# A change to a kernel

A Trainium2 kernel in raw Bass. Each change is traced through the code before it is run; then its result is given, and at the end why.

## The inputs

From the reference program:

~~~python
kernel_name = 'mk_perceiver_d1_seqx_r4_7192e1'
~~~

The reference program's inputs, by name, type and shape:

~~~text
x: float32 [8, 64, 256]
ctx_1024: float32 [8, 1601, 256]
L0_xattn_Wq: float32 [256, 256]
L0_xattn_bq: float32 [256]
L0_xattn_Wk: float32 [256, 256]
L0_xattn_bk: float32 [256]
L0_xattn_Wv: float32 [256, 256]
L0_xattn_bv: float32 [256]
L0_xattn_Wo: float32 [256, 256]
L0_xattn_bo: float32 [256]
L0_attn_Wq: float32 [256, 256]
L0_attn_bq: float32 [256]
L0_attn_Wk: float32 [256, 256]
L0_attn_bk: float32 [256]
L0_attn_Wv: float32 [256, 256]
L0_attn_bv: float32 [256]
L0_ffn_centroids: float32 [8, 256]
L0_ffn_routing_bias: float32 [8]
L0_ffn_Wfc_r: float32 [8, 1024, 256]
L0_ffn_Wproj_r: float32 [8, 256, 1024]
L0_ffn_Wfc_sh: float32 [2, 1024, 256]
L0_ffn_Wproj_sh: float32 [2, 256, 1024]
~~~

## The kernel

This version passes the check below. Parts that the changes do not touch are left out, as marked.

~~~python
from contextlib import ExitStack
import concourse.bass as bass
from concourse import mybir
ALU = mybir.AluOpType
ACT = mybir.ActivationFunctionType
AX_X = mybir.AxisListType.X
F32 = mybir.dt.float32
F32R = mybir.dt.float32r
U32 = mybir.dt.uint32
P = 128
D = 256
C = D // P
B, SQ, KV = 8, 64, 1601
T = B // 2
N = B * SQ
F = 1024
J = F // P
SHARED, ROUTED, TOP = 2, 8, 2
KT = -(-KV // P)
KREM = KV - (KT - 1) * P
BANK = 512
SCH = -(-KV // BANK)
TG = -(-KT // 4)
STEP_W = C * P + D
EPS = 1e-5
SCALE = 1.0 / 16.0
# ... lines 27 to 32 left out
HALF = N // 2
UNITS = 2 * SHARED * J
TAIL = 2
XWQT, XWKT, XWVT, XWO, AWQ, AWK, AWVT = range(7)
XBQ, XBK, XBV, ABQ, ABK, CENT = range(6)
NCOLS = CENT + ROUTED
WARM = 10
def scols(ch):
    return slice(ch * BANK, min(KV, (ch + 1) * BANK))
def plan():
# ... lines 43 to 45 left out
    for t in range(T - 1):
        c, late = t - 1, t - 2
        order += [("T", t, 0), *having(late, "probT"), ("T", t, 1), *having(c, "mixT"), ("T", t, 2),
                  *having(late, "z"), ("T", t, 3), *having(c, "proj"), *having(late, "norm3"), *having(c, "norm2")]
        if t == 0:
            order += [("bias_folds", ), ("W", t, 0, 4)]
# ... lines 52 to 58 stand in the diff
              ("W", t, 2, 4), ("split", 1), ("split", 2), ("split", 3), ("split", 4), ("W", t, 4, 8), ("xn2T", c),
              ("W", t, 8, 9), ("xn3T", late), ("W", t, 9, 12), ("split", 5), ("xl", late), ("W", t, 12, KT),
              ("tq", c), ("v", c), ("mixT", t), ("sc", c), ("hid", 0), ("split", 6), ("proj", t), ("route", 0),
              ("hid", 1), ("route", 1), ("split", 7), ("norm2", t), ("split", 8), ("split", 9), ("exp2", c),
# ... lines 63 to 81 left out
def build(nc, x_d, ctx_d, ctx_rest_d, ctxT_start_d, ctxT_rest_d, squares_d, cols_d, rows_d, experts_d, out_d, slot_x_d, results_d):
    with ExitStack() as whole:
        def sb(name, shape, dt=F32, stack=whole):
            return stack.enter_context(nc.sbuf_tensor(name, shape, dt))
        def sem(name):
            return whole.enter_context(nc.semaphore(name))
        ident = sb("ident", [P, P])
        mask = sb("mask", [P, P])
        neghalf = sb("neghalf", [P, T])
        tri = sb("tri", [P, P], F32R)
        ones_r = sb("ones_r", [P, P], F32R)
        ones = sb("ones", [P, P])
# ... lines 94 to 97 left out
        cols = sb("cols", [P, C, NCOLS])
        rows = sb("rows", [P, 2 * D + ROUTED])
        vecs = sb("vecs", [P, 2 * C])
        xs = sb("xs", [P, T, D])
        xn = sb("xn", [P, T, D + 2])
        xT = sb("xT", [P, C, N])
        xh = sb("xh", [P, C, N], F32R)
        xl = sb("xl", [P, C, N], F32R)
        cq = sb("cq", [P, T])
        stats = sb("stats", [P, T, 6])
        mv = sb("mv", [P, T, 2])
        veps = sb("veps", [P, T])
        rstd = sb("rstd", [P, T])
        cmax = sb("cmax", [P, SCH])
        small = sb("small", [P, 8])
        nb = sb("nb", [P, 1])
        lsum = sb("lsum", [P, 2, SCH])
        linv = sb("linv", [P, 2])
        c2 = sb("c2", [P, 1])
# ... lines 117 to 122 stand in the diff
        idx8 = sb("idx8", [P, T, 8], U32)
        idxf = sb("idxf", [P, T, TOP])
        hot = sb("hot", [P, TOP, T, ROUTED])
        gat = sb("gat", [P, TOP, T, ROUTED])
        chosen = sb("chosen", [P, T, ROUTED], F32R)
        before = sb("before", [P, T + 1, ROUTED], F32R)
# ... lines 129 to 132 left out
        after = sb("after", [P, OVER, ROUTED])
# ... lines 134 to 148 left out
        with ExitStack() as phase1:
# ... lines 150 to 155 left out
            squares = sb("squares", [P, 7, C, D + 1], F32, phase1)
            aq = sb("aq", [P, C, D], F32, phase1)
            wvo = sb("wvo", [P, C, D], F32, phase1)
            a2 = sb("a2", [P, C, D], F32, phase1)
            bcast = sb("bcast", [P, 3, C, P], F32, phase1)
            wrow = sb("wrow", [P, 2, D + 1], F32, phase1)
            product = sb("product", [P, D], F32, phase1)
            qT = sb("qT", [P, C, N], F32, phase1)
            prob = sb("prob", [P, KV], F32, phase1)
            probT = sb("probT", [P, KT, P], F32, phase1)
            mix = sb("mix", [P, D], F32, phase1)
            mixT = sb("mixT", [P, C, P], F32, phase1)
            xn2T = sb("xn2T", [P, C, P], F32, phase1)
            tq = sb("tq", [P, C, P], F32, phase1)
            v2 = sb("v2", [P, D], F32, phase1)
            prob2 = sb("prob2", [P, P], F32, phase1)
            prob2T = sb("prob2T", [P, P], F32, phase1)
            sm = sb("sm", [P, P], F32, phase1)
# ... lines 174 to 198 left out
        token_no = sb("token_no", [P, N])
        places = sb("places", [P, DIRECT, N], F32R)
        xrow = sb("xrow", [P, RING, D + 2])
        second = sb("second", [P, T, D + 2])
        psum = whole.enter_context(nc.psum_tensor("psum", [P, 8 * BANK], F32))
        def bank(b, lo=0, n=BANK):
            return psum[:, b * BANK + lo:b * BANK + lo + n]
        PT = 4
        PO = 6
        CHAIN = 7
        def chain_bank(t):
# ... lines 210 to 217 stand in the diff
        ring_in = [sem(f"ring{b}_in") for b in range(RING)]
        xrow_in = [sem(f"xrow{b}_in") for b in range(RING)]
        consts = sem("consts")
        pool_own, dve_own = sem("pool_own"), sem("dve_own")
        bcast_ready, warm_ready = sem("bcast_ready"), sem("warm_ready")
        fold_ps, fold_act, fold_dve = sem("fold_ps"), sem("fold_act"), sem("fold_dve")
        var_ready, rstd_ready = sem("var_ready"), sem("rstd_ready")
        xn1_ready, xT_ps, xT_sb, q_ps, q_sb = (
            sem("xn1_ready"), sem("xT_ps"), sem("xT_sb"), sem("q_ps"), sem("q_sb"))
        scores_ps, nb_ready, exp_done = sem("scores_ps"), sem("nb_ready"), sem("exp_done")
        probT_ps, probT_act, probT_dve = sem("probT_ps"), sem("probT_act"), sem("probT_dve")
        pv_ps, mix_ready, mixT_ps, mixT_sb = sem("pv_ps"), sem("mix_ready"), sem("mixT_ps"), sem("mixT_sb")
        proj_ps, x1_ready, xn2_ready, xn2T_ps, xn2T_sb = (
            sem("proj_ps"), sem("x1_ready"), sem("xn2_ready"), sem("xn2T_ps"), sem("xn2T_sb"))
        tq_ps, tq_sb, c2_sb = sem("tq_ps"), sem("tq_sb"), sem("c2_sb")
        sc2_ps, sm_ready, nb2_ready, prob2_ready = (
            sem("sc2_ps"), sem("sm_ready"), sem("nb2_ready"), sem("prob2_ready"))
        v_ps, v_sb, prob2T_ps, prob2T_sb = sem("v_ps"), sem("v_sb"), sem("prob2T_ps"), sem("prob2T_sb")
        z_ps, x2_ready, xn3_ready, xn3T_ps, xn3T_sb = (
            sem("z_ps"), sem("x2_ready"), sem("xn3_ready"), sem("xn3T_ps"), sem("xn3T_sb"))
        xh_ready, xl_ready = sem("xh_ready"), sem("xl_ready")
        route_ps, rz_ready, sig_ready, gap_ready, tanh_done = (
            sem("route_ps"), sem("rz_ready"), sem("sig_ready"), sem("gap_ready"), sem("tanh_done"))
        chosen_ready, rank_ps, expert_ready, rows_of_ready = (
            sem("chosen_ready"), sem("rank_ps"), sem("expert_ready"), sem("rows_of_ready"))
        slots_zeroed, scattered, second_ready, notes_ready, noted = (
            sem("slots_zeroed"), sem("scattered"), sem("second_ready"), sem("notes_ready"), sem("noted"))
        whi_ready, wlo_ready = sem("whi_ready"), sem("wlo_ready")
        hidden_ps, gelu_done, hhi_ready, hlo_ready = (
            sem("hidden_ps"), sem("gelu_done"), sem("hhi_ready"), sem("hlo_ready"))
        down_ps = sem("down_ps")
        results_zeroed, places_ready, combined_ps = sem("results_zeroed"), sem("places_ready"), sem("combined_ps")
        last_hi_ready, last_lo_ready = sem("last_hi_ready"), sem("last_lo_ready")
        xrowT_ps, xrowT_sb, slot_hidden_ps, slot_gelu = (
            sem("xrowT_ps"), sem("xrowT_sb"), sem("slot_hidden_ps"), sem("slot_gelu"))
        slot_down_ps, y_rows_ready, y_rows_out = (
            sem("slot_down_ps"), sem("y_rows_ready"), sem("y_rows_out"))
        slot_hhi_ready, slot_hlo_ready, dhi_ready, dlo_ready = (
            sem("slot_hhi_ready"), sem("slot_hlo_ready"), sem("dhi_ready"), sem("dlo_ready"))
        picked_in = [sem(f"picked{k}_in") for k in range(TOP)]
        y_ready, y_out = sem("y_ready"), sem("y_out")
        x3_ready = sem("x3_ready")
        H_BANKS, TAIL_BANKS = (0, 1, 4), (7, 5)
        SHARED_BANK = 2
# ... lines 262 to 268 stand in the diff
            return H_BANKS[n % LEAD] if n < UNITS - TAIL else TAIL_BANKS[n - (UNITS - TAIL)]
# ... lines 270 to 277 stand in the diff
                for half, part in enumerate((ctxT_start_d, ctxT_rest_d)):
                    sp.dma_start(ctxT[t % 2][half][:, :, :, :], part[t]).then_inc(ctxT_in[t % 2][half], 16)
            def load_ctx(t):
                if t >= 2:
                    sp.wait_ge(pv_ps, t - 1)
                sp.dma_start(ctx[t % 2][:, :, 0:KT - 1, :], ctx_d[t]).then_inc(ctx_in[t % 2], 16)
                sp.dma_start(ctx[t % 2][0:KREM, :, KT - 1, :], ctx_rest_d[t]).then_inc(ctx_rest_in[t % 2], 16)
            load_ctxT(0)
            sp.dma_start(squares[:, 2:7], squares_d[:, 2:7]).then_inc(squares_in, 16)
            load_ctx(0)
            load_ctxT(1)
            sp.dma_start(rows[:, :], rows_d.partition_broadcast(P)).then_inc(rows_in, 16)
# ... lines 290 to 293 left out
            sp.dma_start(raw[0][:, :, :], experts_d[0]).then_inc(raw_in[0], 16)
            sp.wait_ge(pv_ps, T - 1)
            sp.wait_ge(scores_ps, SCH * (T - 1))
            sp.dma_start(raw[1][:, :, :], experts_d[1]).then_inc(raw_in[1], 16)
            sp.wait_ge(consts, 7)
            sp.dma_start(slot_x_d.rearrange("(s p) d -> p s d", p=P),
# ... lines 300 to 305 left out
            sp.wait_ge(pv_ps, T)
            load(2, 2)
            load(3, 3)
            sp.wait_ge(wlo_ready, J)
            load(0, 0)
            sp.wait_ge(wlo_ready, 2 * J)
# ... lines 312 to 316 left out
            sp.wait_ge(scattered, 16 * TOP * T)
            for b in range(RING):
                load_rows(b, b)
            sp.wait_ge(expert_ready, 1)
            def feed(b, slot):
                expert = sp.value_load(expert_of[0:1, bass.ds(slot, 1)], min_val=0, max_val=ROUTED - 1)
                sp.wait_ge(noted, slot - RING + 1)
                load_rows(b, slot)
                sp.wait_ge(slot_hidden_ps, 2 * (slot - RING) + 2)
                sp.wait_ge(dlo_ready, 2 * (slot - RING) + 2)
# ... lines 327 to 332 left out
            sp.wait_ge(y_rows_out, 16 * (SLOTS - DIRECT))
            results = results_d[0:TOP * N].rearrange("(k t p) d -> p k t d", k=TOP, p=P)
            for k in range(TOP):
                sp.dma_start(picked[:, k, :, :], results[:, k, :, :]).then_inc(picked_in[k], 16)
            for half in range(2):
                sp.wait_ge(y_ready, half + 1)
                sp.dma_start(out_d[half * HALF:(half + 1) * HALF, :].rearrange("(t p) d -> p t d", p=P),
                             xs[:, 2 * half:2 * half + 2, :]).then_inc(y_out, 16)
            sp.wait_ge(y_out, 16 * 2)
        @block.gpsimd
        def _(pool):
            own = [0]
            def link(ins):
                own[0] += 1
                ins.then_inc(pool_own, 1)
                pool.wait_ge(pool_own, own[0])
            pool.memset(neghalf[:, :], -0.5).then_inc(consts, 1)
            link(pool.memset(ident[:, :], 0.0))
            pool.affine_select(out=ident[:, :], in_=ident[:, :], compare_op=ALU.not_equal, fill=1.0, base=0,
                               pattern=[[-1, P]], channel_multiplier=1).then_inc(consts, 1)
            pool.memset(ones[:, :], 1.0).then_inc(consts, 1)
# ... lines 354 to 356 left out
            pool.memset(mask[SQ:P, 0:SQ], MASKED).then_inc(consts, 1)
            pool.wait_ge(consts, 4)
            pool.tensor_copy(ones_r[:, :], ones[:, :])
            pool.affine_select(out=tri[:, :], in_=ones[:, :], compare_op=ALU.is_ge, fill=0.0, base=-1,
                               pattern=[[1, P]], channel_multiplier=-1).then_inc(consts, 1)
            link(pool.memset(empty_row[:, :], 0.0))
            pool.iota(empty_row[:, D:D + 1], pattern=[[0, 1]], base=TOP * N, channel_multiplier=1,
                      allow_small_or_imprecise_dtypes=True).then_inc(consts, 1)
            pool.wait_ge(consts, 6)
            link(pool.iota(iota128[:, :], pattern=[[P, ROUTED]], base=0, channel_multiplier=0,
                           allow_small_or_imprecise_dtypes=True))
            link(pool.iota(over_no[:, :, :], pattern=[[1, OVER], [0, ROUTED]], base=0, channel_multiplier=0,
                           allow_small_or_imprecise_dtypes=True))
            link(pool.iota(expert_f[:, :], pattern=[[1, SLOTS]], base=0, channel_multiplier=0,
                           allow_small_or_imprecise_dtypes=True))
            link(pool.iota(xn[:, :, D], pattern=[[P, T]], base=0, channel_multiplier=1,
                           allow_small_or_imprecise_dtypes=True))
            link(pool.tensor_copy(before[:, 0, :], empty_row[:, 0:ROUTED]))
            link(pool.memset(ones8[:, :], 1.0))
# ... lines 376 to 383 stand in the diff
                    pool.wait_ge(var_ready, NORMS[what, t])
                    pool.tensor_tensor(rstd[:, t:t + 1], veps[:, t:t + 1], neghalf[:, t:t + 1], ALU.pow
                                       ).then_inc(rstd_ready, 1)
            pool.wait_ge(probT_ps, TG * T)
            link(pool.iota(token_no[:, :], pattern=[[1, N]], base=0, channel_multiplier=0,
                           allow_small_or_imprecise_dtypes=True))
            pool.iota(second[:, :, D], pattern=[[P, T]], base=N, channel_multiplier=1,
                      allow_small_or_imprecise_dtypes=True).then_inc(second_ready, 1)
            for t in range(T):
                pool.wait_ge(xn3_ready, t + 1)
                pool.tensor_copy(second[:, t, 0:D], xn[:, t, 0:D]).then_inc(second_ready, 1)
# ... lines 395 to 398 left out
            for k, rows_k in enumerate((xn, second)):
# ... lines 400 to 403 left out
            for t in range(T):
                pool.tensor_tensor(xs[:, t, :], xs[:, t, :], xn[:, t, 0:D], ALU.add).then_inc(x3_ready, 1)
            def place_last(n):
# ... lines 407 to 409 left out
                link(pool.tensor_scalar(token_of[:, 0, n:n + 1], number, N - 0.5, float(N), ALU.is_gt, ALU.mult))
                link(pool.tensor_tensor(token_of[:, 1, n:n + 1], number, token_of[:, 0, n:n + 1], ALU.subtract))
# ... lines 412 to 424 left out
                                        in_=y_rows[:, slot, :], in_offset=None).then_inc(y_rows_out, 16)
            place_last(1)
        @block.tensor
# ... lines 428 to 439 stand in the diff
                        ins = mm(bank(b, at + m, 1), squares[:, left, k, m * P:(m + 1) * P],
                                 cols[:, k, col:col + 1], k == 0, k == C - 1)
                return ins
            def fold_row(b, spread, right):
                for k in range(C):
                    ins = mm(bank(b, 0, D + 1), bcast[:, spread, k, :], squares[:, right, k, :], k == 0, k == C - 1)
                return ins
# ... lines 447 to 481 stand in the diff
                if t >= 1:
                    pe.wait_ge(exp_done, SCH * (t - 1) + ch + 1)
                s = scols(ch)
                at = slice(s.start - ch // 2 * 2 * BANK, s.stop - ch // 2 * 2 * BANK)
                for c in range(C):
                    for b in range(2):
                        ins = mm(psum[b * SQ:(b + 1) * SQ, s], qT[:, c, t * P + b * SQ:t * P + (b + 1) * SQ],
                                 ctxT[t % 2][ch // 2][:, b, c, at], c == 0, c == C - 1)
                ins.then_inc(scores_ps, 1)
            def transpose_probs(t, g):
                if g == 0:
                    pe.wait_ge(exp_done, SCH * (t + 1))
# ... lines 494 to 508 left out
            def weigh(t, k0, k1):
                if k0 == 0:
                    pe.wait_ge(ctx_in[t % 2], 16 * (t // 2 + 1))
                    if t == 0:
                        pe.wait_ge(fold_dve, 2)
# ... lines 514 to 528 left out
            def chain_mixT(t):
                pe.wait_ge(mix_ready, t + 1)
                if t == 0:
                    pe.wait_ge(fold_dve, 4)
# ... lines 533 to 537 left out
            def chain_proj(t):
                pe.wait_ge(mixT_sb, t + 1)
                if t == 0:
                    pe.wait_ge(fold_act, 2)
# ... lines 542 to 549 left out
            def chain_tq(t):
                pe.wait_ge(xn2T_sb, t + 1)
                if t == 0:
                    pe.wait_ge(fold_act, 3)
# ... lines 554 to 558 left out
            def chain_scores(t):
                pe.wait_ge(tq_sb, C * (t + 1))
                for c in range(C):
                    ins = mm(bank(chain_bank(t), 0, P), tq[:, c, :], xn2T[:, c, :], c == 0, c == C - 1)
                ins.then_inc(sc2_ps, 1)
            def chain_v(t):
# ... lines 565 to 568 left out
                for c in range(C):
                    ins = mm(bank(V_BANKS[t], 0, D), xn2T[:, c, :], squares[:, AWVT, c, 0:D], c == 0, c == C - 1)
                ins.then_inc(v_ps, 1)
            def chain_prob2T(t):
# ... lines 573 to 576 left out
                pe.transpose(bank(LATE_BANKS[t], 0, P), prob2[:, :], ident[:, :]).then_inc(prob2T_ps, 1)
            def chain_z(t):
                pe.wait_ge(prob2T_sb, t + 1)
                mm(bank(LATE_BANKS[t], 0, D), prob2T[:, :], v2[:, :], True, True).then_inc(z_ps, 1)
            def chain_xn3T(t):
                pe.wait_ge(xn3_ready, t + 1)
# ... lines 583 to 591 stand in the diff
                             squares[:, XWO, k, 0:D], k == 0, k == C - 1)
            ins.then_inc(fold_ps, 1)
            for m in range(C):
                for k in range(C):
# ... lines 596 to 608 stand in the diff
            def route(t):
                pe.wait_ge(xn3T_sb, t + 1)
                for c in range(C):
                    ins = mm(bank(ROUTE_BANK, t * ROUTED, ROUTED), xT[:, c, t * P:(t + 1) * P],
                             cols[:, c, CENT:CENT + ROUTED], c == 0, c == C - 1)
                ins.then_inc(route_ps, 1)
            def ranks():
                pe.wait_ge(chosen_ready, 1)
                mm(bank(RANK_BANK, 0, (T + 1) * ROUTED), ones_r[:, :], before[:, :, :].rearrange("p t e -> p (t e)"),
                   True, False)
                mm(bank(RANK_BANK, 0, T * ROUTED), tri[:, :], chosen[:, :, :].rearrange("p t e -> p (t e)"),
                   False, True).then_inc(rank_ps, 1)
            def hidden(n, tok):
                w, j, _ = unit_at(n)
                h = bank(hidden_bank(n), 0, tok.stop - tok.start)
                parts = ((0, xh), (0, xl), (1, xh))
                for c in range(C):
                    for p, (wp, xp) in enumerate(parts):
                        ins = mm(h, parted[w][:, j, wp, c * P:(c + 1) * P], xp[:, c, tok],
# ... lines 628 to 655 left out
            mine = {"T": transpose_probs, "bias_folds": bias_folds, "S": scores, "W": weigh, "mixT": chain_mixT, "proj": chain_proj,
# ... lines 657 to 713 left out
            unit_hidden(UNITS - 1)
            unit_down(UNITS - 2)
            combine(1, range(2))
            unit_down(UNITS - 1)
# ... lines 718 to 740 stand in the diff
                act.activation(prob[:, s], psum[:, s], ACT.Exp, bias=nb[:, :], accum_out=lsum[:, t % 2, ch:ch + 1]
                               ).then_inc(exp_done, 1)
            def probT_copy(t, g):
# ... lines 744 to 746 left out
                if g == TG - 1:
                    ins = act.activation(probT[0:KREM, KT - 1, :], bank(PT + g % 2, 0, P)[0:KREM, :], ACT.Copy)
                else:
                    ins = act.activation(probT[:, 4 * g:4 * g + 4, :].rearrange("p k n -> p (k n)"),
                                         bank(PT + g % 2), ACT.Copy)
                ins.then_inc(probT_act, 1)
            def xn2T_copy(t):
                act.wait_ge(xn2T_ps, t + 1)
                act.activation(xn2T[:, :, :].rearrange("p c n -> p (c n)"), bank(chain_bank(t), 0, D), ACT.Copy
                               ).then_inc(xn2T_sb, 1)
            def tq_copy(t):
                act.wait_ge(tq_ps, t + 1)
                if t == 0:
                    act.wait_ge(fold_dve, 3)
                for c in range(C):
                    act.activation(tq[:, c, :], bank(chain_bank(t), c * P, P), ACT.Identity,
                                   bias=vecs[:, C + c:C + c + 1]).then_inc(tq_sb, 1)
# ... lines 764 to 767 left out
            def prob2T_copy(t):
                act.wait_ge(prob2T_ps, t + 1)
                act.activation(prob2T[:, :], bank(LATE_BANKS[t], 0, P), ACT.Copy).then_inc(prob2T_sb, 1)
            def xn3T_copy(t):
                tok = slice(t * P, (t + 1) * P)
# ... lines 773 to 776 left out
                act.activation(xh[:, :, tok], xT[:, :, tok], ACT.Copy).then_inc(xh_ready, 1)
            def split_high(j, w):
                act.activation(parted[w][:, j, 0, :], raw[w][:, j, :], ACT.Copy).then_inc(whi_ready, 1)
# ... lines 780 to 788 left out
            def stage(n):
# ... lines 790 to 796 left out
                act.activation(hhi[:, n % LEAD, :], hraw[:, n % LEAD, :], ACT.Copy).then_inc(hhi_ready, 1)
# ... lines 798 to 802 left out
            def gates():
                act.wait_ge(gap_ready, 1)
                act.activation(gap[:, :], gap[:, :], ACT.Tanh, scale=0.5).then_inc(tanh_done, 1)
# ... lines 806 to 814 left out
            act.wait_ge(fold_ps, 3)
            act.activation(wvo[:, :, :].rearrange("p c d -> p (c d)"), bank(PT), ACT.Copy).then_inc(fold_act, 1)
            act.wait_ge(fold_ps, 4)
            act.activation(a2[:, :, :].rearrange("p c d -> p (c d)"), bank(PT + 1), ACT.Copy, scale=SCALE
                           ).then_inc(fold_act, 1)
            mine = {"T": probT_copy, "exp": exps, "xn2T": xn2T_copy, "tq": tq_copy, "exp2": exp2,
# ... lines 821 to 826 left out
            def slot_features(slot, half):
# ... lines 828 to 830 left out
                act.activation(slot_hhi[:, half, :], slot_h[:, half, :], ACT.Copy).then_inc(slot_hhi_ready, 1)
            def last_high(n, b):
# ... lines 833 to 835 left out
                act.activation(last_hi[:, n, :], bank(SLOT_OUT_BANKS[b % 2], 0, D), ACT.Copy,
                               scale=slot_notes[:, slot, 1:2]).then_inc(last_hi_ready, 1)
# ... lines 838 to 858 left out
        def _(dve):
            own = [0]
            def link(ins):
                own[0] += 1
                ins.then_inc(dve_own, 1)
                dve.wait_ge(dve_own, own[0])
            def stats_of(t):
                link(dve.bn_stats(stats[:, t, :], xs[:, t, :]))
                link(dve.bn_aggr(mv[:, t, :], stats[:, t, :]))
                dve.tensor_scalar(veps[:, t:t + 1], mv[:, t, 1:2], EPS, None, ALU.add).then_inc(var_ready, 1)
            def norm(t, ready):
                dve.wait_ge(rstd_ready, ready)
                return dve.tensor_scalar(xn[:, t, 0:D], xs[:, t, :], mv[:, t, 0:1], rstd[:, t:t + 1],
                                         ALU.subtract, ALU.mult)
            def q_dot_bk(out, t, attention):
# ... lines 874 to 906 stand in the diff
                if ch == SCH - 1:
                    link(ins)
                    link(dve.tensor_reduce(small[:, 0:1], cmax[:, :], AX_X, ALU.max))
                    link(dve.tensor_tensor(small[:, 1:2], small[:, 0:1], cq[:, t:t + 1], ALU.add))
                    if t >= 1:
                        dve.wait_ge(exp_done, SCH * t)
                    dve.tensor_tensor(nb[:, :], cq[:, t:t + 1], small[:, 1:2], ALU.subtract).then_inc(nb_ready, 1)
# ... lines 914 to 929 stand in the diff
                    dve.wait_ge(probT_ps, TG * t + g + 1)
                    dve.tensor_copy(probT[:, 4 * g:4 * g + 4, :].rearrange("p k n -> p (k n)"),
                                    bank(PT + g % 2)).then_inc(probT_dve, 1)
            def mix_scale(t):
                dve.wait_ge(exp_done, SCH * (t + 1))
                link(dve.tensor_reduce(small[:, 2:3], lsum[:, t % 2, :], AX_X, ALU.add))
                link(dve.reciprocal(linv[:, 0:1], small[:, 2:3]))
                dve.wait_ge(pv_ps, t + 1)
                dve.tensor_scalar(mix[:, :], bank(PO, 0, D), linv[:, 0:1], None, ALU.mult).then_inc(mix_ready, 1)
            def mixT_copy(t):
                dve.wait_ge(mixT_ps, t + 1)
                dve.tensor_copy(mixT[:, :, :].rearrange("p c n -> p (c n)"), bank(chain_bank(t), 0, D)
                                ).then_inc(mixT_sb, 1)
            def x1_add(t):
                dve.wait_ge(proj_ps, t + 1)
                dve.tensor_tensor(xs[:, t, :], bank(chain_bank(t), 0, D), xs[:, t, :], ALU.add).then_inc(x1_ready, 1)
            def norm2(t):
                norm(t, NORMS["proj", t]).then_inc(xn2_ready, 1)
            def c2_dot(t):
                dve.wait_ge(xn2_ready, t + 1)
                dve.wait_ge(fold_dve, 4)
                q_dot_bk(c2[:, :], t, 1).then_inc(c2_sb, 1)
            def softmax2(t):
                dve.wait_ge(sc2_ps, t + 1)
                dve.wait_ge(c2_sb, t + 1)
                dve.tensor_tensor(sm[:, :], bank(chain_bank(t), 0, P), mask[:, :], ALU.add).then_inc(sm_ready, 1)
# ... lines 956 to 958 left out
                dve.tensor_tensor(nb2[:, :], c2[:, :], small2[:, 1:2], ALU.subtract).then_inc(nb2_ready, 1)
            def v_copy(t):
                dve.wait_ge(v_ps, t + 1)
                dve.tensor_tensor(v2[:, :], bank(V_BANKS[t], 0, D), rows[:, D:2 * D], ALU.add).then_inc(v_sb, 1)
            def x2_add(t):
# ... lines 964 to 966 left out
                dve.scalar_tensor_tensor(xs[:, t, :], bank(LATE_BANKS[t], 0, D), linv[:, 1:2], xs[:, t, :],
                                         ALU.mult, ALU.add).then_inc(x2_ready, 1)
                dve.wait_ge(x2_ready, t + 1)
                stats_of(t)
            def norm3(t):
                norm(t, NORMS["z", t]).then_inc(xn3_ready, 1)
            def split_x(t):
                tok = slice(t * P, (t + 1) * P)
# ... lines 975 to 977 left out
            def x1_stats(t):
# ... lines 979 to 981 left out
            def weigh(t, k0, k1):
                if k1 == KT:
                    mix_scale(t)
            def split_low(q, j, w):
                dve.wait_ge(whi_ready, q + 1)
                dve.tensor_tensor(parted[w][:, j, 1, :], raw[w][:, j, :], parted[w][:, j, 0, :].bitcast(F32),
                                  ALU.subtract).then_inc(wlo_ready, 1)
            def stage(n):
                dve.wait_ge(hhi_ready, n + 1)
                dve.tensor_tensor(hlo[:, n % LEAD, :], hraw[:, n % LEAD, :], hhi[:, n % LEAD, :].bitcast(F32),
                                  ALU.subtract).then_inc(hlo_ready, 1)
            def route():
# ... lines 994 to 996 left out
                dve.tensor_tensor(rz[:, 1, :, :], z,
                                  rows[:, 2 * D:2 * D + ROUTED].unsqueeze(1).to_broadcast([P, T, ROUTED]),
                                  ALU.add).then_inc(rz_ready, 1)
# ... lines 1000 to 1058 left out
            def gap_of():
                for k in range(TOP):
                    ins = dve.tensor_tensor(gat[:, k, :, :], hot[:, k, :, :], sg[:, 0, :, :], ALU.mult)
                link(ins)
                link(dve.tensor_reduce(g2[:, :, :], gat[:, :, :, :], AX_X, ALU.add))
                dve.tensor_tensor(gap[:, :], g2[:, 0, :], g2[:, 1, :], ALU.subtract).then_inc(gap_ready, 1)
            def gates():
                dve.wait_ge(tanh_done, 1)
                for k, rows_k in enumerate((xn, second)):
                    ins = dve.tensor_scalar(rows_k[:, :, D + 1], gap[:, :], 0.5 - k, 0.5, ALU.mult, ALU.add)
# ... lines 1069 to 1073 left out
                dve.tensor_copy(slot_notes[:, bass.ds(slot, 1), :].rearrange("p s n -> p (s n)"), xrow[:, b, D:D + 2]
                                ).then_inc(noted, 1)
            def split_down(slot, b, half):
                steps = slice(4 * half, 4 * half + 4)
# ... lines 1078 to 1084 stand in the diff
                    "feat": stage, "rz": route, "top2": top2,
                    "indices": indices, "hot": mark, "choices": choices, "place": place,
                    "place_experts": place_experts, "place_rows": place_rows, "place_tokens": place_tokens,
                    "tables": tables, "gap": gap_of, "gates": gates,
                    "slot_rows": lambda: rows_copy(0, 0), "slot_down": lambda half: split_down(0, 0, half)}
            for what, *args in ORDER:
                if what in mine:
                    mine[what](*args)
            def low_features(slot, half):
                dve.wait_ge(slot_hhi_ready, 2 * slot + half + 1)
                dve.tensor_tensor(slot_hlo[:, half, :], slot_h[:, half, :], slot_hhi[:, half, :].bitcast(F32),
                                  ALU.subtract).then_inc(slot_hlo_ready, 1)
            def add_picked(k):
                dve.wait_ge(x3_ready, T)
                dve.wait_ge(picked_in[k], 16)
                link(dve.tensor_tensor(xs[:, :, :], xs[:, :, :], picked[:, k, :, :], ALU.add))
            def last_low(n, b):
# ... lines 1102 to 1104 left out
                dve.scalar_tensor_tensor(last_lo[:, n, :], bank(SLOT_OUT_BANKS[b % 2], 0, D), slot_notes[:, slot, 1:2],
                                         last_hi[:, n, :].bitcast(F32), ALU.mult, ALU.subtract
                                         ).then_inc(last_lo_ready, 1)
            def slot_step(slot, b, direct=None):
# ... lines 1109 to 1121 left out
                else:
                    dve.wait_ge(slot_down_ps, slot + 1)
                    dve.wait_ge(noted, slot + 1)
                    dve.tensor_scalar(y_rows[:, bass.ds(slot, 1), :].rearrange("p s d -> p (s d)"),
                                      bank(SLOT_OUT_BANKS[b % 2], 0, D),
                                      slot_notes[:, bass.ds(slot, 1), 1:2].rearrange("p s n -> p (s n)"), None,
                                      ALU.mult).then_inc(y_rows_ready, 1)
# ... lines 1129 to 1139 left out
            for half in range(2):
                dve.wait_ge(combined_ps, DIRECT - 1 + half + 1)
                flat = xs[:, 2 * half:2 * half + 2, :].rearrange("p t d -> p (t d)")
                dve.tensor_tensor(flat, bank(SHARED_BANK + half), flat, ALU.add).then_inc(y_ready, 1)
def kernel(**inputs):
# ... lines 1145 to 1149 left out
    def up(w):
        return w.reshape(-1, J, P, C, P).transpose(0, 4, 1, 3, 2).reshape(-1, P, J, C * P)
    def down(w):
        return w.reshape(-1, D, J, P).transpose(0, 3, 2, 1)
    squares = np.stack([a["L0_xattn_Wq"].T, a["L0_xattn_Wk"].T, a["L0_xattn_Wv"].T, a["L0_xattn_Wo"],
                        a["L0_attn_Wq"], a["L0_attn_Wk"], a["L0_attn_Wv"].T])
    beside = np.stack([a["L0_xattn_bq"], a["L0_xattn_bk"], a["L0_xattn_bv"], a["L0_xattn_bo"],
                       a["L0_attn_bq"], a["L0_attn_bk"], a["L0_attn_bv"]])
    squares = np.concatenate([squares, beside[:, :, None]], axis=2)
    ctx = a["ctx_1024"].reshape(T, 2, KV, D)
# ... lines 1160 to 1166 stand in the diff
        "ctxT_rest_dram": ctxT[..., 2 * BANK:],
        "squares_dram": squares.reshape(7, C, P, D + 1).transpose(2, 0, 1, 3),
        "cols_dram": np.concatenate([np.stack([a["L0_xattn_bq"], a["L0_xattn_bk"], a["L0_xattn_bv"],
                                               a["L0_attn_bq"], a["L0_attn_bk"]]),
# ... lines 1171 to 1179 left out
    out = nc.dram_tensor("out_dram", (N, D), mb.dt.float32, kind="ExternalOutput").ap()
    slot_x = nc.dram_tensor("slot_x_dram", (SLOTS * P, D + 2), mb.dt.float32, kind="Internal").ap()
    results = nc.dram_tensor("results_dram", (TOP * N + SLOTS * P, D), mb.dt.float32, kind="Internal").ap()
    build(nc, *args, out, slot_x, results)
    r = run_bass_kernel_spmd(nc, [arrays], core_ids=[0])
    return r.results[0]["out_dram"].reshape(B, SQ, D)
~~~

## The check

Each version is built for the chip and then run in the instruction-level simulator with its race detector on. The run must end, and the outputs must be finite and agree with the reference within bounds. A version can fail by a data race, a semaphore race, a deadlock, NaN or inf, wrong values, a read of memory that it has not written, or a refusal by the build. The simulator fills memory that was never written with NaN and refuses most reads of bytes that still belong to an earlier tile.

## Change 1, to the kernel above

~~~diff
--- before.py
+++ after.py
@@ -52,7 +52,7 @@
         order += [("S", t + 1, 0), ("S", t + 1, 1), *having(c, "xn2T"), *having(late, "xn3T", "xl"),
                   ("S", t + 1, 2), *having(c, "tq"), ("S", t + 1, 3), ("exp", t + 1, 0), ("exp", t + 1, 1),
                   *([("W", t, 0, 3)] if t else []), *having(c, "sc", "v", "exp2"),
-                  ("exp", t + 1, 2), ("exp", t + 1, 3), ("W", t, 3 if t else 4, KT)]
+                  ("exp", t + 1, 2), ("exp", t + 1, 3), *([] if t else [("x_bias", )]), ("W", t, 3 if t else 4, KT)]
     t, c, late = T - 1, T - 2, T - 3
     order += [("T", t, 0), ("T", t, 1), ("probT", late), ("mixT", c), ("T", t, 2), ("z", late), ("T", t, 3),
               ("proj", c), ("W", t, 0, 1), ("split", 0), ("norm3", late), ("W", t, 1, 2), ("norm2", c),
@@ -117,6 +117,7 @@
         small2 = sb("small2", [P, 8])
         nb2 = sb("nb2", [P, 1])
         lsum2 = sb("lsum2", [P, 2])
+        first_of_table = sb("first_of_table", [P, 1])
         rz = sb("rz", [P, 2, T, ROUTED])
         sg = sb("sg", [P, 2, T, ROUTED])
         top8 = sb("top8", [P, T, 8])
@@ -210,8 +211,10 @@
             return CHAIN if t < T - 1 else PT + 1
         V_BANKS = (PT, PT, 3, PT + 1)
         LATE_BANKS = (PO, 3, CHAIN, PT + 1)
-        x_in, query_squares_in, squares_in, cols_in, rows_in = (
-            sem("x_in"), sem("query_squares_in"), sem("squares_in"), sem("cols_in"), sem("rows_in"))
+        x_start_in, x_rest_in, squares_in, cols_in, rows_in = (
+            sem("x_start_in"), sem("x_rest_in"), sem("squares_in"), sem("cols_in"), sem("rows_in"))
+        query_squares_in = [sem("query_squares0_in"), sem("query_squares1_in")]
+        vec_ps, vecs_ready = sem("vec_ps"), sem("vecs_ready")
         ctx_in, ctx_rest_in = [sem("ctx0_in"), sem("ctx1_in")], [sem("ctx0_rest_in"), sem("ctx1_rest_in")]
         ctxT_in = [[sem("ctxT0_start_in"), sem("ctxT0_rest_in")], [sem("ctxT1_start_in"), sem("ctxT1_rest_in")]]
         raw_in = [sem("raw0_in"), sem("raw1_in")]
@@ -262,7 +265,7 @@
         SLOT_OUT_BANKS, SLOT_X_BANK = (4, 6), 5
         ROUTE_BANK, RANK_BANK = 6, 7
         ORDER = plan()
-        NORMS = {item: 2 + n for n, item in enumerate(item for item in ORDER if item[0] in ("proj", "z"))}
+        NORMS = {item: 3 + n for n, item in enumerate(item for item in ORDER if item[0] in ("proj", "z"))}
         def unit_at(n):
             return n // (2 * J), n % J, (n // J) % 2
         def hidden_bank(n):
@@ -270,8 +273,10 @@
         block = whole.enter_context(nc.Block())
         @block.sync
         def _(sp):
-            sp.dma_start(squares[:, 0:2], squares_d[:, 0:2]).then_inc(query_squares_in, 16)
-            sp.dma_start(cols[:, :, :], cols_d.rearrange("(c p) n -> p c n", p=P)).then_inc(cols_in, 16)
+            sp.dma_start(xs[:, 0:1, :], x_d[:, 0:1]).then_inc(x_start_in, 16)
+            for c in range(C):
+                sp.dma_start(squares[:, 0:2, c, :], squares_d[:, 0:2, c, :]).then_inc(query_squares_in[c], 16)
+            sp.dma_start(xs[:, 1:T, :], x_d[:, 1:T]).then_inc(x_rest_in, 16)
             def load_ctxT(t):
                 if t >= 2:
                     sp.wait_ge(scores_ps, SCH * (t - 1))
@@ -376,8 +381,9 @@
             pool.iota(iota8[:, :, :], pattern=[[0, T], [1, ROUTED]], base=0, channel_multiplier=0,
                       allow_small_or_imprecise_dtypes=True).then_inc(consts, 1)
             pool.wait_ge(consts, 7)
-            pool.wait_ge(var_ready, 1)
-            pool.tensor_tensor(rstd[:, :], veps[:, :], neghalf[:, :], ALU.pow).then_inc(rstd_ready, 1)
+            for n, tiles in enumerate((slice(0, 1), slice(1, T))):
+                pool.wait_ge(var_ready, n + 1)
+                pool.tensor_tensor(rstd[:, tiles], veps[:, tiles], neghalf[:, tiles], ALU.pow).then_inc(rstd_ready, 1)
             for what, *args in ORDER:
                 if what in ("proj", "z"):
                     t, = args
@@ -428,12 +434,6 @@
         def _(pe):
             def mm(out, lhsT, rhs, first, last):
                 return pe.matmul(out, lhsT, rhs, start=first, stop=last)
-            def fold(b, left, right):
-                for m in range(C):
-                    for k in range(C):
-                        ins = mm(bank(b, m * D, D), squares[:, left, k, m * P:(m + 1) * P],
-                                 squares[:, right, k, 0:D], k == 0, k == C - 1)
-                ins.then_inc(fold_ps, 1)
             def fold_vec(b, at, left, col):
                 for m in range(C):
                     for k in range(C):
@@ -447,35 +447,45 @@
             pe.wait_ge(warm_ready, 1)
             for _ in range(WARM):
                 mm(bank(CHAIN, 0, P), sm[:, :], sm[:, :], True, True)
-            pe.wait_ge(query_squares_in, 16)
-            fold(0, XWQT, XWKT)
+            for k in range(C):
+                pe.wait_ge(query_squares_in[k], 16)
+                for m in range(C):
+                    ins = pe.matmul(bank(0, m * D, D), squares[:, XWQT, k, m * P:(m + 1) * P], squares[:, XWKT, k, 0:D],
+                                    start=k == 0, stop=k == C - 1, skip_group_check=True)
+            ins.then_inc(fold_ps, 1)
+            def transpose_x(t, b, at):
+                pe.wait_ge(xn1_ready, t + 1)
+                for c in range(C):
+                    ins = pe.transpose(bank(b, at + c * P, P), xn[:, t, c * P:(c + 1) * P], ident[:, :])
+                return ins
+            def query(t, b, at):
+                for m in range(C):
+                    for k in range(C):
+                        ins = mm(bank(b, at + m * P, P), aq[:, k, m * P:(m + 1) * P],
+                                 xT[:, k, t * P:(t + 1) * P], k == 0, k == C - 1)
+                return ins
+            pe.wait_ge(consts, 7)
+            transpose_x(0, PT, 0).then_inc(xT_ps, 1)
             pe.wait_ge(cols_in, 16)
-            fold_vec(1, D + 1, XWKT, XBQ)
+            fold_vec(1, D + 1, XWKT, XBQ).then_inc(vec_ps, 1)
             pe.wait_ge(bcast_ready, 1)
             fold_row(1, 0, XWQT).then_inc(fold_ps, 1)
-            pe.wait_ge(consts, 7)
-            for t in range(T):
-                pe.wait_ge(xn1_ready, t + 1)
-                for c in range(C):
-                    ins = pe.transpose(bank(PT + t // 2, (t % 2) * D + c * P, P),
-                                       xn[:, t, c * P:(c + 1) * P], ident[:, :])
-                if t % 2 == 1:
-                    ins.then_inc(xT_ps, 1)
             pe.wait_ge(fold_act, 1)
-            for t in range(T):
-                pe.wait_ge(xT_sb, t // 2 + 1)
-                tok = slice(t * P, (t + 1) * P)
-                for m in range(C):
-                    for k in range(C):
-                        ins = mm(bank(PO + t // 2, (t % 2) * D + m * P, P), aq[:, k, m * P:(m + 1) * P],
-                                 xT[:, k, tok], k == 0, k == C - 1)
-                if t % 2 == 1:
-                    ins.then_inc(q_ps, 1)
+            pe.wait_ge(xT_sb, 1)
+            query(0, PO, 0).then_inc(q_ps, 1)
+            transpose_x(1, PT + 1, 0)
+            transpose_x(2, PT + 1, D).then_inc(xT_ps, 1)
+            transpose_x(3, CHAIN, 0).then_inc(xT_ps, 1)
+            pe.wait_ge(xT_sb, 2)
+            query(1, PT, 0)
+            query(2, PT, D).then_inc(q_ps, 1)
+            def last_query():
+                pe.wait_ge(xT_sb, 3)
+                query(3, CHAIN, 0).then_inc(q_ps, 1)
             def scores(t, ch):
-                if t % 2 == 0 and ch == 0:
-                    pe.wait_ge(q_sb, t // 2 + 1)
-                if t == 0 and ch == 0:
-                    pe.wait_ge(fold_act, 1)
+                if ch == 0:
+                    pe.wait_ge(q_sb, (1, 2, 2, 3)[t])
+                if t == 0 and ch == 1:
                     pe.wait_ge(fold_dve, 1)
                 if ch % 2 == 0:
                     pe.wait_ge(ctxT_in[t % 2][ch // 2], 16 * (t // 2 + 1))
@@ -583,9 +593,13 @@
                 for c in range(C):
                     ins = pe.transpose(bank(LATE_BANKS[t], c * P, P), xn[:, t, c * P:(c + 1) * P], ident[:, :])
                 ins.then_inc(xn3T_ps, 1)
-            for ch in range(SCH):
+            for ch in range(2):
+                scores(0, ch)
+            last_query()
+            for ch in range(2, SCH):
                 scores(0, ch)
             pe.wait_ge(squares_in, 16)
+            pe.wait_ge(q_sb, 2)
             for m in range(C):
                 for k in range(C):
                     ins = mm(bank(PT, m * D, D), squares[:, XWVT, k, m * P:(m + 1) * P],
@@ -596,13 +610,13 @@
                     ins = mm(bank(PT + 1, m * D, D), squares[:, AWQ, k, m * P:(m + 1) * P],
                              squares[:, AWK, k, 0:D], k == 0, k == C - 1)
             ins.then_inc(fold_ps, 1)
-            pe.wait_ge(q_sb, 2)
             pe.wait_ge(bcast_ready, 2)
             for k in range(C):
                 ins = mm(bank(PO, 0, D), bcast[:, 1, k, :], squares[:, XWO, k, 0:D], k == 0, k == C - 1)
             ins.then_inc(fold_ps, 1)
             pe.wait_ge(fold_act, 3)
             def bias_folds():
+                pe.wait_ge(q_sb, 3)
                 fold_vec(CHAIN, D + 1, AWK, ABQ)
                 pe.wait_ge(bcast_ready, 3)
                 fold_row(CHAIN, 2, AWQ).then_inc(fold_ps, 1)
@@ -718,23 +732,41 @@
             combine(1, range(2, T))
         @block.scalar
         def _(act):
-            act.dma_start(xs[:, :, :], x_d.rearrange("(t p) d -> p t d", p=P)).then_inc(x_in, 16)
+            act.dma_start(cols[:, :, :], cols_d.rearrange("(c p) n -> p c n", p=P)).then_inc(cols_in, 16)
+            act.wait_ge(warm_ready, 1)
+            act.activation(first_of_table[:, :], sm[:, 0:1], ACT.Copy)
+            def spread(n, col):
+                for c in range(C):
+                    ins = act.activation(bcast[:, n, c, :], ones[:, :], ACT.Copy, scale=cols[:, c, col:col + 1])
+                ins.then_inc(bcast_ready, 1)
+            def xT_copy(n, start, stop, b):
+                act.wait_ge(xT_ps, n + 1)
+                act.activation(xT[:, :, start * P:stop * P].rearrange("p c (t n) -> p t c n", n=P),
+                               bank(b, 0, (stop - start) * D).rearrange("p (t c n) -> p t c n", c=C, n=P), ACT.Copy
+                               ).then_inc(xT_sb, 1)
+            def qT_copy(n, start, stop, b):
+                act.wait_ge(q_ps, n + 1)
+                for c in range(C):
+                    ins = act.activation(qT[:, c, start * P:stop * P].rearrange("p (t n) -> p t n", n=P),
+                                         bank(b, 0, (stop - start) * D).rearrange("p (t c n) -> p t c n", c=C, n=P)[:, :, c, :],
+                                         ACT.Identity, bias=vecs[:, c:c + 1])
+                ins.then_inc(q_sb, 1)
+            act.wait_ge(xT_ps, 1)
+            act.activation(xT[:, :, 0:P], bank(PT, 0, D).rearrange("p (c n) -> p c n", c=C), ACT.Copy).then_inc(xT_sb, 1)
+            act.wait_ge(consts, 3)
+            act.wait_ge(cols_in, 16)
+            spread(0, XBK)
             act.wait_ge(fold_ps, 1)
             act.activation(aq[:, :, :].rearrange("p c d -> p (c d)"), bank(0), ACT.Copy, scale=SCALE
                            ).then_inc(fold_act, 1)
-            for h in range(2):
-                act.wait_ge(xT_ps, h + 1)
-                act.activation(xT[:, :, 2 * h * P:2 * (h + 1) * P].rearrange("p c (t n) -> p t c n", t=2),
-                               bank(PT + h).rearrange("p (t c n) -> p t c n", t=2, c=C), ACT.Copy
-                               ).then_inc(xT_sb, 1)
-            act.wait_ge(fold_dve, 1)
-            for h in range(2):
-                act.wait_ge(q_ps, h + 1)
-                for c in range(C):
-                    ins = act.activation(qT[:, c, 2 * h * P:2 * (h + 1) * P].rearrange("p (t n) -> p t n", t=2),
-                                         bank(PO + h).rearrange("p (t c n) -> p t c n", t=2, c=C)[:, :, c, :],
-                                         ACT.Identity, bias=vecs[:, c:c + 1])
-                ins.then_inc(q_sb, 1)
+            act.wait_ge(vecs_ready, 1)
+            qT_copy(0, 0, 1, PO)
+            xT_copy(1, 1, 3, PT + 1)
+            xT_copy(2, 3, 4, CHAIN)
+            spread(1, XBV)
+            spread(2, ABK)
+            qT_copy(1, 1, 3, PT)
+            qT_copy(2, 3, 4, CHAIN)
             def exps(t, ch):
                 act.wait_ge(nb_ready, t + 1)
                 s = scols(ch)
@@ -874,33 +906,33 @@
                 return dve.tensor_tensor_reduce(product[:, :], xn[:, t, 0:D], wrow[:, attention, 0:D], 1.0,
                                                 wrow[:, attention, D:D + 1], ALU.mult, ALU.add, out)
             dve.memset(sm[:, :], 0.0).then_inc(warm_ready, 1)
-            dve.wait_ge(x_in, 16)
-            for t in range(T):
+            dve.wait_ge(x_start_in, 16)
+            stats_of(0)
+            dve.wait_ge(x_rest_in, 16)
+            dve.bn_stats(stats[:, 1, :], xs[:, 1, :])
+            dve.wait_ge(consts, 7)
+            def norm_x(t):
+                dve.tensor_scalar(xn[:, t, 0:D], xs[:, t, :], mv[:, t, 0:1], rstd[:, t:t + 1],
+                                  ALU.subtract, ALU.mult).then_inc(xn1_ready, 1)
+            dve.wait_ge(rstd_ready, 1)
+            norm_x(0)
+            for t in range(2, T):
                 ins = dve.bn_stats(stats[:, t, :], xs[:, t, :])
             link(ins)
-            for t in range(T):
+            for t in range(1, T):
                 ins = dve.bn_aggr(mv[:, t, :], stats[:, t, :])
             link(ins)
-            dve.tensor_scalar(veps[:, :], mv[:, :, 1], EPS, None, ALU.add).then_inc(var_ready, 1)
-            dve.wait_ge(consts, 7)
-            dve.wait_ge(cols_in, 16)
-            def spread(n, col):
-                for c in range(C):
-                    ins = dve.tensor_scalar(bcast[:, n, c, :], ones[:, :], cols[:, c, col:col + 1], None, ALU.mult)
-                ins.then_inc(bcast_ready, 1)
-            spread(0, XBK)
-            dve.wait_ge(rstd_ready, 1)
-            for t in range(T):
-                dve.tensor_scalar(xn[:, t, 0:D], xs[:, t, :], mv[:, t, 0:1], rstd[:, t:t + 1],
-                                  ALU.subtract, ALU.mult).then_inc(xn1_ready, 1)
+            dve.tensor_scalar(veps[:, 1:T], mv[:, 1:T, 1], EPS, None, ALU.add).then_inc(var_ready, 1)
+            dve.wait_ge(vec_ps, 1)
+            dve.tensor_scalar(vecs[:, 0:C], bank(1, D + 1, C), SCALE, None, ALU.mult).then_inc(vecs_ready, 1)
+            dve.wait_ge(rstd_ready, 2)
+            for t in range(1, T):
+                norm_x(t)
             dve.wait_ge(fold_ps, 2)
-            dve.tensor_scalar(wrow[:, 0, :], bank(1, 0, D + 1), SCALE, None, ALU.mult)
-            dve.tensor_scalar(vecs[:, 0:C], bank(1, D + 1, C), SCALE, None, ALU.mult).then_inc(fold_dve, 1)
+            dve.tensor_scalar(wrow[:, 0, :], bank(1, 0, D + 1), SCALE, None, ALU.mult).then_inc(fold_dve, 1)
             dve.wait_ge(fold_dve, 1)
             for t in range(T):
                 link(q_dot_bk(cq[:, t:t + 1], t, 0))
-            spread(1, XBV)
-            spread(2, ABK)
             def max_chunk(t, ch):
                 dve.wait_ge(scores_ps, SCH * t + ch + 1)
                 ins = dve.tensor_reduce(cmax[:, ch:ch + 1], psum[:, scols(ch)], AX_X, ALU.max)
@@ -914,16 +946,17 @@
             for ch in range(SCH):
                 max_chunk(0, ch)
             dve.wait_ge(fold_ps, 5)
-            dve.tensor_copy(mix[:, :], bank(PO, 0, D)).then_inc(fold_dve, 1)
+            dve.tensor_copy(v2[:, :], bank(PO, 0, D)).then_inc(fold_dve, 1)
             def bias_folds():
                 dve.wait_ge(fold_ps, 6)
                 dve.tensor_scalar(vecs[:, C:2 * C], bank(CHAIN, D + 1, C), SCALE, None, ALU.mult).then_inc(fold_dve, 1)
                 dve.tensor_scalar(wrow[:, 1, :], bank(CHAIN, 0, D + 1), SCALE, None, ALU.mult).then_inc(fold_dve, 1)
+            def x_bias():
                 dve.wait_ge(fold_dve, 2)
                 dve.wait_ge(rows_in, 16)
-                link(dve.tensor_tensor(mix[:, :], mix[:, :], rows[:, 0:D], ALU.add))
+                link(dve.tensor_tensor(v2[:, :], v2[:, :], rows[:, 0:D], ALU.add))
                 for t in range(T):
-                    ins = dve.tensor_tensor(xs[:, t, :], xs[:, t, :], mix[:, :], ALU.add)
+                    ins = dve.tensor_tensor(xs[:, t, :], xs[:, t, :], v2[:, :], ALU.add)
                 link(ins)
             def probT_copy(t, g):
                 if g == 1:
@@ -1078,7 +1111,7 @@
                 dve.wait_ge(dhi_ready, 2 * slot + half + 1)
                 dve.tensor_tensor(dlo[b % 2][:, steps, :], ring[b][:, steps, C * P:STEP_W],
                                   dhi[b % 2][:, steps, :].bitcast(F32), ALU.subtract).then_inc(dlo_ready, 1)
-            mine = {"T": probT_copy, "bias_folds": bias_folds, "S": max_chunk, "W": weigh, "mixT": mixT_copy, "proj": x1_stats,
+            mine = {"T": probT_copy, "bias_folds": bias_folds, "x_bias": x_bias, "S": max_chunk, "W": weigh, "mixT": mixT_copy, "proj": x1_stats,
                     "norm2": norm2, "norm3": norm3,
                     "tq": c2_dot, "sc": softmax2, "v": v_copy, "z": x2_add, "xl": split_x,
                     "split": lambda q: split_low(q, q % J, q // J % 2),
@@ -1160,7 +1193,7 @@
     whole = (KT - 1) * P
     ctxT = ctx.reshape(T, 2, KV, C, P).transpose(0, 4, 1, 3, 2)
     arrays = {
-        "x_in_dram": a["x"].reshape(N, D),
+        "x_in_dram": a["x"].reshape(T, P, D).transpose(1, 0, 2),
         "ctx_dram": ctx[:, :, :whole].reshape(T, 2, KT - 1, P, D).transpose(0, 3, 1, 2, 4),
         "ctx_rest_dram": ctx[:, :, whole:].transpose(0, 2, 1, 3),
         "ctxT_start_dram": ctxT[..., :2 * BANK],
~~~

### Trace

**Step 1. Hunks in order.**
- Plan: item `("x_bias", )` after `("exp", 1, 3)` when t = 0.
- New SBUF `first_of_table` [P, 1].
- Semaphores: `x_in` becomes `x_start_in` and `x_rest_in`, `query_squares_in` becomes a pair, and `vec_ps` and `vecs_ready` are new.
- `NORMS` starts at 3.
- SP loads `xs` tile 0, `squares[:, 0:2, c, :]` for c = 0, 1, then `xs` tiles 1 to 3. `cols` moves to the ACT queue.
- Pool: two `rstd` powers.
- PE: `fold` removed. An inline fold in bank 0 has k outside m and `skip_group_check=True`. Transposes and queries use PT, PO, PT+1 and CHAIN, and `last_query` sits among the scores.
- PE: `q_sb` waits moved, and `bias_folds` waits for 3.
- ACT: takes `spread`, `xT_copy` and `qT_copy`.
- DVE: split statistics, and an early `vecs` read of bank 1.
- DVE: `v2` replaces `mix` for the folded bias, with `x_bias` split off.
- Host: `x` is laid out [P, T, D].

**Step 2. Loads and layout.** The host array `a["x"].reshape(T, P, D).transpose(1, 0, 2)` puts token t*P + p at [p, t], which is what `xs[:, t, :]` holds. `x_d[:, 0:1]` is [128, 1, 256], equal to its destination. The tiles have separate semaphores, each waited at 16: `x_start_in` before `stats_of(0)`, `x_rest_in` before `bn_stats` of tile 1. Each `squares` part has its own semaphore too, so no wait counts two DMAs in flight.

**Step 3. Norm counters.** `var_ready` gets 1 from `stats_of(0)` and 2 from `veps[:, 1:T]`. Pool answers with `rstd_ready` 1 and 2. The first `proj` norm is therefore number 3, and `NORMS` gives 3. DVE waits for `rstd_ready` 1 before `norm_x(0)` and 2 before tiles 1 to 3. Column 0 of `rstd` is not rewritten by the second power. The numbering holds.

**Step 4. Can the new chain deadlock?** PE needs both `query_squares_in` parts, `consts` 7 and `xn1_ready` 1, none of which depends on PE. It gives `fold_ps` 1, `xT_ps` 1 and `vec_ps` 1. ACT copies xT, spreads (`bcast_ready` 1) and copies aq (`fold_act` 1). DVE gives `vecs_ready` 1 without waiting on ACT. PE gives `fold_ps` 2 and `q_ps` 1, ACT gives `q_sb` 1, then `xT_ps` 2 and 3 feed `xT_sb` 2 and 3. `q_ps` 2 feeds `q_sb` 2. `scores(0, 0)` needs `q_sb` 1, and `scores(0, 1)` needs `fold_dve` 1, which follows `fold_ps` 2. `last_query` then gives `q_ps` 3 and so `q_sb` 3. No wait points backwards.

**Step 5. Bank reuse.** PT holds x tile 0. It is overwritten by `query(1, PT, 0)` only after `xT_sb` 2, and the copy of tile 0 precedes that increment on ACT's strict FIFO. PT+1 is refilled by the AWQ fold after `q_sb` 2, behind the xT copy. PO is refilled after `q_sb` 2, behind `qT_copy(0, ...)`. CHAIN gets `query(3, ...)` after `xT_sb` 3 and `bias_folds` after `q_sb` 3. Bank 0 is read into aq before `q_sb` 1, which gates `scores(0, 0)`. These banks are ordered.

**Step 6. Bank 1.** `fold_vec(1, D + 1, XWKT, XBQ).then_inc(vec_ps, 1)` releases DVE to read columns 257 and 258. PE goes on to `fold_row(1, 0, XWQT)`, which writes columns 0 to 256 of the same bank after `bcast_ready` 1 only. Does anything order the DVE read before that write? `bcast_ready` comes from ACT, which has not yet waited for `vecs_ready`. The answer is no: the columns are disjoint, but the bank and quadrants are shared. The Trainium skill's PSUM page says a TensorE write and a VectorE read of one bank × quadrant at the same time collide, even at disjoint columns. In expected timing PE first waits for the xT copy and two ACT spreads, while DVE needs only `vec_ps`, so the tiny read probably ends first. The bytes never overlap, so this is a possible bank conflict, not a certain one.

**Step 7. The fold in bank 0, by hand.** Each matmul writes 256 fp32 columns, and bank 0 holds both halves of 512.
- k = 0, m = 0: start is true. The bank's bits are cleared, columns 0 to 255 are written and their bits set.
- k = 0, m = 1: start is true again. The bits of the whole bank are cleared, those of columns 0 to 255 included. Columns 256 to 511 are written and their bits set.
- k = 1, m = 0: start is false. The bits of columns 0 to 255 are clear, so the product overwrites the k = 0 partial sum.
- k = 1, m = 1: start is false and the bits are set, so it adds correctly.

The skill's PSUM page states this case: two groups open at once in one bank × quadrant cannot both use `first_mm`, since the second clears the first's bits and no error is raised. Does any line avoid it? The removed `fold` had m outside k and finished each group before opening the next. Here the groups interleave, and `skip_group_check=True` asks for the group check to be skipped. Nothing seeds or repairs columns 0 to 255.

**Step 8. Reach of that loss.** `aq[:, 0, :]` holds only the second 128 terms of a 256-term contraction. All four query tiles use `aq[:, k, ...]` with k = 0, so every qT, every cross-attention score and x1 change. Later top-2 routing can flip on the altered x1. The values stay finite, since the skipped products were only dropped.

**Step 9. Other folds and fold_vec.** In `query`, m is outside k, so each group closes before the next starts. The XWVT and AWQ folds also print m outside k. `fold_vec` followed by `fold_row` in bank 1 clears bits but not the data of columns 257 and 258, and those groups were already complete.

**Step 10. `v2` and `x_bias`.** `v2` is written from PO (`fold_dve` 2) and used in `x_bias` before any `v_copy`, the first of which belongs to c = 0 in a later trip. `fold_dve` runs 1 wrow, 2 v2, 3 vecs, 4 wrow, matching the waits 2, 3 and 4. `x_bias` precedes `("W", 0, 4, KT)`, hence `mix_scale(0)` and every residual addition.

**Step 11. ACT operands.** `first_of_table` reads `sm` after `warm_ready`. `spread` reads `ones` after `consts` 3 and `cols` after `cols_in`. The scale is a [P, 1] fp32 operand, which ACTIVATE accepts. `vecs` is read after `vecs_ready` 1.

**Step 12. Weighing.** Step 7 happens on every schedule: half of one row block of aq is lost. Step 6 is a real missing order within a bank, but it depends on timing and on whether the detector works by bank. The certain fault ranks first. The run is expected to finish with finite outputs beyond the allowed difference.

Verdict before the run: it gives wrong values (chance of passing: 6 in 100).

### Result

The version failed with a data race.

~~~text
PsumBankConflict: PSUM bank conflict (core 0): PE WRITE(psum) and the earlier DVE READ(psum) both use PSUM bank 1, partitions 0-31, and nothing orders them: the earlier instruction is DVE instruction #13 and engine PE is only synchronized with DVE instructions through #6.
Prior Instruction I-2545 : DVE TensorScalarPtr wait:S[vec_ps]>=1 out=[dt.float32@vecs_set:[[4, 128], [1, 2]]] in=[dt.float32@psum_set+769:[[4096, 128], [1, 2]], 0.0625] op0=AluOpType.mult reverse0=False op1=AluOpType.bypass reverse1=False apply_transpose=False is_tensor_scalar_addr=False is_scalar_tensor_tensor=False is_tensor_tensor_scan=False negate_second_output=False  update:S[vecs_ready]++1
Current Instruction I-563 :  PE Matmult wait:S[bcast_ready]>=1 out=[dt.float32@psum_set+512:[[4096, 128], [1, 257]]] in=[dt.float32@squares_set:[[3598, 128], [1, 257]], dt.float32@bcast_set:[[768, 128], [1, 128]]] start_tensor_calc=True stop_tensor_calc=False tile_size=(128, 128) tile_position=(0, 0) 
~~~

## Trying a fix

Step 6 found it: DVE instruction #13 reads `psum_set+769` on `vec_ps`, while PE's 257-column `fold_row` writes bank 1 on `bcast_ready` alone. PE must also wait for `vecs_ready`. Step 7's interleaved groups in bank 0 are mended too, with one bank each.

~~~diff
--- before.py
+++ after.py
@@ -451,6 +451,6 @@
                 pe.wait_ge(query_squares_in[k], 16)
                 for m in range(C):
-                    ins = pe.matmul(bank(0, m * D, D), squares[:, XWQT, k, m * P:(m + 1) * P], squares[:, XWKT, k, 0:D],
-                                    start=k == 0, stop=k == C - 1, skip_group_check=True)
+                    ins = mm(bank(2 * m, 0, D), squares[:, XWQT, k, m * P:(m + 1) * P], squares[:, XWKT, k, 0:D],
+                             k == 0, k == C - 1)
             ins.then_inc(fold_ps, 1)
             def transpose_x(t, b, at):
@@ -470,4 +470,5 @@
             fold_vec(1, D + 1, XWKT, XBQ).then_inc(vec_ps, 1)
             pe.wait_ge(bcast_ready, 1)
+            pe.wait_ge(vecs_ready, 1)
             fold_row(1, 0, XWQT).then_inc(fold_ps, 1)
             pe.wait_ge(fold_act, 1)
@@ -758,6 +759,7 @@
             spread(0, XBK)
             act.wait_ge(fold_ps, 1)
-            act.activation(aq[:, :, :].rearrange("p c d -> p (c d)"), bank(0), ACT.Copy, scale=SCALE
-                           ).then_inc(fold_act, 1)
+            for m in range(C):
+                ins = act.activation(aq[:, m, :], bank(2 * m, 0, D), ACT.Copy, scale=SCALE)
+            ins.then_inc(fold_act, 1)
             act.wait_ge(vecs_ready, 1)
             qT_copy(0, 0, 1, PO)
~~~

`vecs_ready` follows the DVE read, and DVE reaches it without needing the later PE row fold, so the wait orders bank 1 without a cycle. Banks 0 and 2 now hold one fold group each; both are copied before `q_sb` 1, which precedes the scores that reuse them. `fold_act` still rises once, and no space is added. The remaining risk is another unordered access, in the rearranged start or in left-out lines, that this message hid. Chance of passing: 87 in 100.

The patched version passed the check.

The pass confirms that waiting for `vecs_ready` removes the reported conflict and brings no deadlock. It cures that fault, giving up the overlap of `fold_row` with the DVE read. Putting the vector in bank 3, free until `scores(0, 3)`, would keep it. No run tested the split fold or the two-part copy into `aq` alone, so their need rests on Step 7's reading of the code and not on a run. The patched version was not run on a chip.

## Why change 1 failed

The deciding rule is on the Trainium skill's PSUM page: guard by bank × quadrant, not by address. In the passing kernel the DVE read both parts of bank 1 after `fold_ps` 2, behind `fold_row`, and `scores(0, 1)` reached the bank only after `fold_dve` 1. By that page a chip is exposed too: if the two accesses overlap in time it raises PSUM_COLLISION, and colliding reads return wrong data. Whether they would overlap here is not run.

The trace in hindsight. Step 6 reached the real pair and answered that nothing orders it. It then discounted the finding: "so this is a possible bank conflict, not a certain one". Expected timing was assumed to count with a race detector. The timing argument was itself incomplete: "DVE needs only `vec_ps`" leaves out the six DVE instructions, #7 to #12, that stand between `norm_x(0)` and the read, so nothing supports the claim that the read probably ends first. A detector that asks for an ordering needs only the missing edge, and the check lists data races.

Step 12 ("depends on timing and on whether the detector works by bank") repeated the error. It ranked wrong output values, which appear only once the run has ended, above a conflict met at `fold_row`.

Step 7's second fault follows from the printed `start=k == 0` and the `has_written` rules. Its effect on the output is not run: the conflict stopped the failing version, and the patched version puts the m = 0 group in bank 0 and the m = 1 group in bank 2, so neither start clears the other's bits.

To carry over. When a read of one part of a PSUM bank is moved ahead of another engine's later write to that bank in the same 32-partition quadrant, look for a semaphore path from the read to the write, even for disjoint columns. If none exists, rank it as a certain race report whatever the expected timing.
